# The FFN phase's activation and quantised-input DMA transposes move from the SP queue into the ScalarE instruction stream

A Trainium2 kernel in raw Bass, reviewed for correctness before it was run.

## The reference

~~~python
import numpy as np
import jax
import jax.numpy as jnp
def _softmax(x, axis=-1):
    return jax.nn.softmax(x, axis=axis)
def _gelu(x):
    return jax.nn.gelu(x, approximate=True)
def _silu(x):
    return jax.nn.silu(x)
def _sigmoid(x):
    return jax.nn.sigmoid(x)
def _layernorm(x, axis=-1, eps=1e-05):
    m = jnp.mean(x, axis=axis, keepdims=True)
    v = jnp.var(x, axis=axis, keepdims=True)
    return (x - m) / jnp.sqrt(v + eps)
def _scatter_add(tgt, idx, src, axis=0):
    return tgt.at[idx].add(src)
def _segment_sum(src, seg, n):
    return jax.ops.segment_sum(src, seg, n)
kernel_name = 'mk_xattn_ffn_d1_seqx_r4_d64875'
def setup_inputs(seed: int=0):
    np.random.seed(seed)
    _w = jnp.asarray
    def _rec_inputs():
        import jax
        import jax.numpy as jnp
        _rk = jax.random.key(seed)
        x = -0.000125 + 0.9999 * jax.random.normal(jax.random.fold_in(_rk, 1), (8, 256, 512), jnp.float32)
        _lenS = 256 - jax.random.randint(jax.random.fold_in(_rk, 7), (8,), 0, max(1, 256 // 4) + 1, jnp.int32)
        _lenS2 = 256 - jax.random.randint(jax.random.fold_in(_rk, 8), (8,), 0, max(1, 256 // 4) + 1, jnp.int32)
        _ctx_2048P = jax.random.normal(jax.random.fold_in(_rk, 11), (8, 16, 512), jnp.float32)
        _ctx_2048c = jax.random.dirichlet(jax.random.fold_in(_rk, 511), 0.3 * jnp.ones((16,), jnp.float32), (8, 256))
        _ctx_2048t = jnp.einsum('bsk,bkd->bsd', _ctx_2048c, _ctx_2048P)
        _ctx_2048t = _ctx_2048t * jax.lax.rsqrt(jnp.mean(jnp.square(_ctx_2048t)) + 1e-12) * 0.953939
        ctx_2048 = -1.52775e-05 + 0.999936 * (_ctx_2048t + 0.3 * jax.random.normal(jax.random.fold_in(_rk, 611), (8, 256, 512), jnp.float32))
        _validS = jnp.arange(256)[None, :] < _lenS[:, None]
        _validS2 = jnp.arange(256)[None, :] < _lenS2[:, None]
        _causal = jnp.tril(jnp.ones((256, 256), dtype=bool))
        mask_BxS2_ff1 = jnp.where(jnp.ones((8, 256), dtype=bool), 1.0, 0.0).astype(jnp.float32)
        return (x, ctx_2048, mask_BxS2_ff1)
    x, ctx_2048, mask_BxS2_ff1 = _rec_inputs()
    def _L0_xattn_setup():
        import jax, jax.numpy as jnp
        import numpy as np
        H = 512
        NH = 16
        HD = H // NH
        FD = 64
        key = jax.random.key(seed)
        ks = jax.random.split(key, 12)
        B, S = (4, 1024)
        s = 1.0 / np.sqrt(H)
        sf = 1.0 / np.sqrt(HD)
        return {'query': jax.random.normal(ks[0], (B, S, H), jnp.float32), 'key': jax.random.normal(ks[1], (B, S, H), jnp.float32), 'value': jax.random.normal(ks[2], (B, S, H), jnp.float32), 'attention_mask': jnp.ones((B, S), jnp.float32), 'Wq': jax.random.normal(ks[3], (H, H), jnp.float32) * s, 'bq': jnp.zeros((H,), jnp.float32), 'Wk': jax.random.normal(ks[4], (H, H), jnp.float32) * s, 'bk': jnp.zeros((H,), jnp.float32), 'Wv': jax.random.normal(ks[5], (H, H), jnp.float32) * s, 'bv': jnp.zeros((H,), jnp.float32), 'Wqf': jax.random.normal(ks[6], (FD, HD), jnp.float32) * sf, 'Wkf': jax.random.normal(ks[7], (FD, HD), jnp.float32) * sf, 'Wo': jax.random.normal(ks[8], (H, H), jnp.float32) * s, 'bo': jnp.zeros((H,), jnp.float32)}
    _L0_xattn_all = _L0_xattn_setup()
    _L0_xattn_in = {k: v for k, v in _L0_xattn_all.items() if k in ('Wq', 'bq', 'Wk', 'bk', 'Wv', 'bv', 'Wqf', 'Wkf', 'Wo', 'bo')}
    del _L0_xattn_all
    def _L0_ffn_setup():
        import jax, jax.numpy as jnp
        import numpy as np
        EPS = 1e-05
        LN_EPS = 1e-06
        def activation_quant(x):
            scale = 127.0 / jnp.clip(jnp.max(jnp.abs(x), axis=-1, keepdims=True), EPS, None)
            return jnp.clip(jnp.round(x * scale), -128.0, 127.0) / scale
        def weight_quant(w):
            scale = 1.0 / jnp.clip(jnp.mean(jnp.abs(w)), EPS, None)
            return jnp.clip(jnp.round(w * scale), -1.0, 1.0) / scale
        def bit_linear(x, w):
            xq = x + jax.lax.stop_gradient(activation_quant(x) - x)
            wq = w + jax.lax.stop_gradient(weight_quant(w) - w)
            return jnp.einsum('bsh,oh->bso', xq, wq)
        def subln(x, g):
            var = jnp.mean(jnp.square(x), axis=-1, keepdims=True)
            return x * jax.lax.rsqrt(var + LN_EPS) * g
        key = jax.random.key(seed)
        k1, k2, k3, k4 = jax.random.split(key, 4)
        H, I = (512, 2048)
        B, S = (4, 512)
        return {'x': jax.random.normal(k1, (B, S, H), dtype=jnp.float32), 'w_gate': jax.random.normal(k2, (I, H), dtype=jnp.float32) * 0.02, 'w_up': jax.random.normal(k3, (I, H), dtype=jnp.float32) * 0.02, 'w_down': jax.random.normal(k4, (H, I), dtype=jnp.float32) * 0.02, 'subln_weight': jnp.ones((I,), dtype=jnp.float32)}
    _L0_ffn_all = _L0_ffn_setup()
    _L0_ffn_in = {k: v for k, v in _L0_ffn_all.items() if k in ('w_gate', 'w_up', 'w_down', 'subln_weight')}
    del _L0_ffn_all
    return {'x': x, 'ctx_2048': ctx_2048, 'mask_BxS2_ff1': mask_BxS2_ff1, 'L0_xattn_Wq': _L0_xattn_in['Wq'], 'L0_xattn_bq': _L0_xattn_in['bq'], 'L0_xattn_Wk': _L0_xattn_in['Wk'], 'L0_xattn_bk': _L0_xattn_in['bk'], 'L0_xattn_Wv': _L0_xattn_in['Wv'], 'L0_xattn_bv': _L0_xattn_in['bv'], 'L0_xattn_Wqf': _L0_xattn_in['Wqf'], 'L0_xattn_Wkf': _L0_xattn_in['Wkf'], 'L0_xattn_Wo': _L0_xattn_in['Wo'], 'L0_xattn_bo': _L0_xattn_in['bo'], 'L0_ffn_w_gate': _L0_ffn_in['w_gate'], 'L0_ffn_w_up': _L0_ffn_in['w_up'], 'L0_ffn_w_down': _L0_ffn_in['w_down'], 'L0_ffn_subln_weight': _L0_ffn_in['subln_weight']}
def reference(x, ctx_2048, mask_BxS2_ff1, L0_xattn_Wq, L0_xattn_bq, L0_xattn_Wk, L0_xattn_bk, L0_xattn_Wv, L0_xattn_bv, L0_xattn_Wqf, L0_xattn_Wkf, L0_xattn_Wo, L0_xattn_bo, L0_ffn_w_gate, L0_ffn_w_up, L0_ffn_w_down, L0_ffn_subln_weight):
    import jax
    import jax.numpy as jnp
    def _L0_xattn_ref(query, key, value, attention_mask, Wq, bq, Wk, bk, Wv, bv, Wqf, Wkf, Wo, bo):
        import jax, jax.numpy as jnp
        import numpy as np
        H = 512
        NH = 16
        HD = H // NH
        FD = 64
        B, Sq, _ = query.shape
        Sk = key.shape[1]
        def heads(x, W, b, S):
            return (x @ W.T + b).reshape(B, S, NH, HD).transpose(0, 2, 1, 3)
        q = heads(query, Wq, bq, Sq)
        k = heads(key, Wk, bk, Sk)
        v = heads(value, Wv, bv, Sk)
        q_prime = jax.nn.relu(jnp.einsum('bhnd,fd->bhnf', q, Wqf))
        k_prime = jax.nn.relu(jnp.einsum('bhnd,fd->bhnf', k, Wkf))
        k_prime = k_prime * attention_mask[:, None, :, None]
        kv = jnp.einsum('bhnf,bhne->bhfe', k_prime, v)
        qkv = jnp.einsum('bhmf,bhfe->bhme', q_prime, kv)
        k_sum = jnp.sum(k_prime, axis=2)
        qk_sum = jnp.einsum('bhmf,bhf->bhm', q_prime, k_sum)[..., None]
        out = qkv / (qk_sum + 1e-08)
        out = out.transpose(0, 2, 1, 3).reshape(B, Sq, H)
        return out @ Wo.T + bo
    def _L0_ffn_ref(x, w_gate, w_up, w_down, subln_weight):
        import jax, jax.numpy as jnp
        import numpy as np
        EPS = 1e-05
        LN_EPS = 1e-06
        def activation_quant(x):
            scale = 127.0 / jnp.clip(jnp.max(jnp.abs(x), axis=-1, keepdims=True), EPS, None)
            return jnp.clip(jnp.round(x * scale), -128.0, 127.0) / scale
        def weight_quant(w):
            scale = 1.0 / jnp.clip(jnp.mean(jnp.abs(w)), EPS, None)
            return jnp.clip(jnp.round(w * scale), -1.0, 1.0) / scale
        def bit_linear(x, w):
            xq = x + jax.lax.stop_gradient(activation_quant(x) - x)
            wq = w + jax.lax.stop_gradient(weight_quant(w) - w)
            return jnp.einsum('bsh,oh->bso', xq, wq)
        def subln(x, g):
            var = jnp.mean(jnp.square(x), axis=-1, keepdims=True)
            return x * jax.lax.rsqrt(var + LN_EPS) * g
        gate = bit_linear(x, w_gate)
        up = bit_linear(x, w_up)
        activated = up * jnp.square(jax.nn.relu(gate))
        activated = subln(activated, subln_weight)
        return bit_linear(activated, w_down)
    x = x + _L0_xattn_ref(_layernorm(x, axis=-1), ctx_2048, ctx_2048, mask_BxS2_ff1, L0_xattn_Wq, L0_xattn_bq, L0_xattn_Wk, L0_xattn_bk, L0_xattn_Wv, L0_xattn_bv, L0_xattn_Wqf, L0_xattn_Wkf, L0_xattn_Wo, L0_xattn_bo)
    x = x + _L0_ffn_ref(_layernorm(x, axis=-1), L0_ffn_w_gate, L0_ffn_w_up, L0_ffn_w_down, L0_ffn_subln_weight)
    return x
_drawn_inputs = setup_inputs
def setup_inputs(seed=0):
    import zlib
    import numpy as np
    out = dict(_drawn_inputs(seed))
    spreads = {'L0_xattn_bq': (0.0, 0.502),
     'L0_xattn_bk': (0.0, 0.502),
     'L0_xattn_bv': (0.0, 0.1),
     'L0_xattn_bo': (0.0, 0.1),
     'L0_ffn_subln_weight': (1.0, 0.2)}
    factors = {}
    for name, (base, spread) in spreads.items():
        noise = np.random.default_rng([zlib.crc32(name.encode()), seed]).standard_normal(out[name].shape)
        drawn = base * np.exp(spread * noise) if base else spread * noise
        out[name] = jnp.asarray(drawn.astype(out[name].dtype))
    for name, factor in factors.items():
        out[name] = (out[name] * factor).astype(out[name].dtype)
    return out
~~~

## The kernel before

This version passed the check below.

Parts that the change does not touch are left out, as marked.

~~~python
from contextlib import ExitStack
import concourse.bass as bass
from concourse import mybir
F32 = mybir.dt.float32
F16 = mybir.dt.float16
BF16 = mybir.dt.bfloat16
I16 = mybir.dt.int16
I8 = mybir.dt.int8
ALU = mybir.AluOpType
ACT = mybir.ActivationFunctionType
AX_X = mybir.AxisListType.X
RADD = bass.bass_isa.ReduceOp.add
P = 128
B, S, H = 8, 256, 512
NH, HD, FD, FF = 16, 32, 64, 2048
T = B * S
NT = T // P
GT = 4
G = NT // GT
GN = GT * P
BPG = GN // S
TPB = S // P
KC = H // P
PAIRS = NH // 2
FK = FF // P
NC = 3 * KC
ROUND = 1.5 * 2.0 ** 23
CW = FF // 2
NCH = NC * FF // CW
CPM = NCH // 3
KVW = 2 * HD + 2
W_SCALE = 16.0
F_SCALE = 4.0
KV_DOWN = 2.0 ** -8
DEN_SCALE = W_SCALE * F_SCALE * 4.0
LN_EPS, SUB_EPS, CLIP_EPS, DEN_EPS = 1e-5, 1e-6, 1e-5, 1e-8
ORDER = (
# ... lines 38 to 44 left out
CHUNK_AFTER_ACT = [("F", 7), ("Q", 0), ("K", 0), ("K", 2), ("V", 0), ("T", 0), ("T", 1), ("T", 3)]
CHUNK_AFTER_DVE = [("Q", 0), ("Q", 2), ("K", 1), ("K", 3), ("N", 3), ("V", 2), ("T", 2), ("O", 2)]
WEIGH_AFTER = [("F", 7), ("Q", 0), ("Q", 1), ("Q", 2), ("K", 1), ("K", 2), ("K", 3), ("V", 0),
               ("T", 0), ("T", 1), ("T", 2), ("T", 3)]
STAGES = {
# ... lines 50 to 60 left out
PER = {s: sum(1 for o in ORDER if o[0] == s) for s in STAGES}
# ... lines 62 to 89 left out
def layer_kernel(nc, x, ctxT, maskT, wqT, wkT, wvT, woT, wqfT, wkfT, bqT, bkT, bv, bo, wffn, sublnw, out):
    with ExitStack() as top:
        def keep(name, shape, dt=F32):
            return top.enter_context(nc.sbuf_tensor(name, shape, dt))
        ps = top.enter_context(nc.psum_tensor("ps", [P, 8, 512], F32))
        xs = keep("xs", [P, NT, H])
        tern = keep("tern", [P, NC, FF], BF16)
        xq = keep("xq", [P, NT, H], I8)
        xmax = keep("xmax", [P, NT])
        ident = keep("ident", [P, P])
        identh = keep("identh", [P, P], BF16)
        wmean = keep("wmean", [P, 3])
        ln2 = SecondLN(keep, lambda name: top.enter_context(nc.semaphore(name)), xs, xq, xmax)
# ... lines 103 to 105 left out
def attention(nc, ps, xs, tern, ln2, ident, identh, wmean, x, ctxT, maskT, wqT, wkT, wvT, woT, wqfT, wkfT,
              bqT, bkT, bv, bo, wffn):
    with ExitStack() as ctx:
        def sb(name, shape, dt=F32):
            return ctx.enter_context(nc.sbuf_tensor(name, shape, dt))
        def sem(name):
            return ctx.enter_context(nc.semaphore(name))
# ... lines 113 to 134 left out
        bqk = sb("bqk", [P, 2, KC])
        masks = sb("masks", [P, NT])
        maskh = sb("maskh", [P, NT], F16)
        maskl = sb("maskl", [P, NT], F16)
        st = sb("st", [P, GT, 6])
        mv = sb("mv", [P, GT, 2])
# ... lines 141 to 604 left out
                elif stage == "V":
                    mm = products(ps_bank, [x for c in range(KC) for x in tokens_first("v", (ctxh, ctxl), c, i)])
                elif stage == "O":
                    pe.wait_ge(w_low, 3)
                    pe.wait_ge(drained["T"], g * GT + i + 1)
                    mm = products(ps_bank, [x for c in range(KC) for x in tokens_first("o", (xnTh, xnTl), c, i)])
                elif stage in "XT":
                    if stage == "X":
                        pe.wait_ge(ident_ok, 4)
                        pe.wait_ge(xn_ok, g * GT + i + 1)
                    else:
                        pe.wait_ge(drained["N"], g * 2 * GT + 2 * i + 2)
                    src = xn if stage == "X" else o_tiles
                    for c in range(KC):
                        mm = nc.tensor.transpose(ps_bank[:, c * P:(c + 1) * P], src[:, i % 2, c * P:(c + 1) * P],
                                                 ident[:, :])
                elif stage == "F":
                    t, j = divmod(i, 2)
                    pe.wait_ge(feat_ok, 1)
                    pe.wait_ge(drained["K"], g * KC + 2 * j + 2)
                    for k in range(2):
                        mm = products(ps_bank[:, 256 * k:256 * k + 256], split(
                            [a[:, 2 * j + k, t * P:(t + 1) * P] for a in (qkTh, qkTl)],
                            [f[:, 0, :] for f in (feath, featl)]))
                elif stage == "R":
                    pe.wait_ge(drained["Q"], g * KC + i // 2 + 1)
                    k = i % 2
                    mm = products(ps_bank, split([f[:, 1, k * P:(k + 1) * P] for f in (feath, featl)],
                                                 [a[:, i // 2, :] for a in (qkTh, qkTl)]))
                elif stage == "S":
                    b, j = divmod(i, 2)
                    pe.wait_ge(drained["F"], g * 2 * GT + 2 * TPB * (b + 1))
                    pe.wait_ge(drained["V"], g * GT + TPB * (b + 1))
                    pe.wait_ge(mask_cols, g * 2 + 2)
                    for k in range(4):
                        a = 4 * j + k
                        mm = products(ps_bank[:, KVW * k:KVW * k + 2 * HD + 1], [
                            x for t in range(TPB * b, TPB * b + TPB)
                            for x in split([f[:, t, a * P:(a + 1) * P] for f in kf],
                                           [v[:, t, a, 0:2 * HD + 1] for v in (vh, vl)])])
                elif stage == "N":
                    t, j = divmod(i, 2)
                    pe.wait_ge(kv_split, g + 1)
                    pe.wait_ge(drained["R"], g * PAIRS + 4 * j + 4)
                    for k in range(4):
                        a = 4 * j + k
                        mm = products(ps_bank[:, KVW * k:KVW * k + KVW], split(
                            [f[:, a, t * P:(t + 1) * P] for f in qf], [m[:, t // TPB, a, :] for m in (kvh, kvl)]))
                mm.then_inc(filled[stage], 1)
            for c in range(KC):
                pe.wait_ge(wk_low, c + 1)
                pe.wait_ge(ctx_split, c + 1)
                for m in range(KC):
                    mm = products(ps[:, first_bank("K", m), :], channels_first("k", (ctxh, ctxl), c, m),
                                  c == 0, c == KC - 1)
                    if c == KC - 1:
                        mm.then_inc(filled["K"], 1)
            pe.wait_ge(w_low, 1)
            for t in range(GT):
                products(ps[:, first_bank("V", t), :], [x for c in range(KC) for x in
                         tokens_first("v", (ctxh, ctxl), c, t)]).then_inc(filled["V"], 1)
            for stage, i in ORDER:
                unit(0, stage, i, True, False)
            with pe.Fori(1, G - 1) as g:
                for stage, i in ORDER:
                    unit(g, stage, i, False, False)
            for stage, i in ORDER:
                if stage not in "KV":
                    unit(G - 1, stage, i, False, True)
def mean_and_variance(nc, dve, link, stats, means, var, ready):
    dve.drain()
    for t in range(GT):
        i = nc.vector.bn_aggr(means[:, t, :], stats[:, t, :])
    link(i)
    nc.vector.tensor_scalar(var[:, :], means[:, :, 1], LN_EPS, None, ALU.add).then_inc(ready, 1)
class SecondLN:
    def __init__(self, keep, sem, xs, xq, xmax):
        self.xs, self.xq, self.xmax = xs, xq, xmax
        self.stats = keep("ln2_stats", [P, GT, 6])
        self.means = keep("ln2_means", [P, GT, 2])
        self.var, self.sd = keep("ln2_var", [P, GT]), keep("ln2_sd", [P, GT])
        self.t, self.rstd = keep("ln2_t", [P, GT]), keep("ln2_rstd", [P, GT])
        self.ends = keep("ln2_ends", [P, 2, GT])
        self.qscale = keep("ln2_qscale", [P, GT])
        self.var_ok, self.sd_ok = sem("ln2_var_ok"), sem("ln2_sd_ok")
    def statistics(self, nc, dve, g, o, t):
        dve.drain()
        tile = self.xs[:, bass.ds(g * GT + (o * GT + t), 1), :]
        nc.vector.bn_stats(self.stats[:, t, :], tile)
        nc.vector.tensor_reduce(self.ends[:, 0, t:t + 1], tile, AX_X, ALU.max)
        nc.vector.tensor_reduce(self.ends[:, 1, t:t + 1], tile, AX_X, ALU.min)
    def largest(self, nc, dve, link):
        ends, mean = self.ends, self.means[:, :, 0]
        mean_and_variance(nc, dve, link, self.stats, self.means, self.var, self.var_ok)
        nc.vector.tensor_tensor(ends[:, 0, :], ends[:, 0, :], mean, ALU.subtract)
        link(nc.vector.tensor_tensor(ends[:, 1, :], mean, ends[:, 1, :], ALU.subtract))
        link(nc.vector.tensor_tensor(ends[:, 0, :], ends[:, 0, :], ends[:, 1, :], ALU.max))
    def scale(self, nc, dve, link, g, o):
        ends, q = self.ends, self.qscale
        dve.wait_ge(self.sd_ok, g + (o + 1))
        newton(nc, link, self.sd, self.var, self.t, self.rstd)
        link(nc.vector.tensor_tensor(ends[:, 0, :], ends[:, 0, :], self.rstd[:, :], ALU.mult))
        nc.vector.tensor_scalar(self.xmax[:, bass.ds(g * GT + o * GT, GT)], ends[:, 0, :], CLIP_EPS, None, ALU.max)
        link(nc.vector.tensor_scalar(ends[:, 1, :], ends[:, 0, :], CLIP_EPS, None, ALU.max))
        link(nc.vector.reciprocal(q[:, :], ends[:, 1, :]))
        link(nc.vector.scalar_tensor_tensor(out=q[:, :], in0=q[:, :], scalar=127.0, in1=self.rstd[:, :],
                                            op0=ALU.mult, op1=ALU.mult))
    def quantise(self, nc, link, g, o, tiles):
        for t in tiles:
            at = bass.ds(g * GT + (o * GT + t), 1)
            i = nc.vector.tensor_scalar(self.xq[:, at, :], self.xs[:, at, :], self.means[:, t, 0:1],
                                        self.qscale[:, t:t + 1], ALU.subtract, ALU.mult)
        link(i)
def newton(nc, link, sd, var, t, rstd):
    link(nc.vector.reciprocal(rstd[:, :], sd[:, :]))
    link(nc.vector.tensor_tensor(t[:, :], rstd[:, :], rstd[:, :], ALU.mult))
    link(nc.vector.tensor_tensor(t[:, :], t[:, :], var[:, :], ALU.mult))
    link(nc.vector.tensor_scalar(t[:, :], t[:, :], -0.5, 1.5, ALU.mult, ALU.add))
    link(nc.vector.tensor_tensor(rstd[:, :], rstd[:, :], t[:, :], ALU.mult))
def ffn(nc, ps, xs, tern, xq, xmax, ln2, identh, wmean, sublnw, out):
    with ExitStack() as ctx:
        def sb(name, shape, dt=F32):
            return ctx.enter_context(nc.sbuf_tensor(name, shape, dt))
        def sem(name):
            return ctx.enter_context(nc.semaphore(name))
        NB = FF // 512
        subln = sb("subln", [P, FF])
        xqb = sb("xqb", [P, 2, H], BF16)
        xqT = sb("xqT", [P, 2, KC, P], BF16)
        relu = sb("relu", [P, 2, 512])
        relu2 = sb("relu2", [P, 2, 512])
        acts = sb("acts", [P, 2, FF])
        actg = sb("actg", [P, 2, FF])
        square = sb("square", [P, 2, FF // 2], BF16)
        aq = sb("aq", [P, 2, FF], I16)
        aqTi = sb("aqTi", [P, 2, FK, P], I16)
        aqT = sb("aqT", [P, 2, FK, P], BF16)
        res = sb("res", [P, 2, H])
        cube = sb("cube", [P, NT])
        cube2 = sb("cube2", [P, NT])
        down_scale = sb("down_scale", [P, 1])
        k3 = sb("k3", [P, 1])
        ssq = sb("ssq", [P, 2, 2])
        amax = sb("amax", [P, 2, 2])
        mean2, var, sd = sb("mean2", [P, 1]), sb("var", [P, 1]), sb("sdf", [P, 1])
        nt, rstd, cr = sb("nt", [P, 1]), sb("rstdf", [P, 1]), sb("cr", [P, 1])
        mx, my, inv, qs = sb("mx", [P, 1]), sb("my", [P, 1]), sb("inv", [P, 1]), sb("qs", [P, 1])
        dq = sb("dq", [P, NT])
        subln_in = sem("subln_in")
        xqb_ok, x0_filled, x0_ok = sem("xqb_ok"), sem("x0_filled"), sem("x0_ok")
        xqT_in = [sem(f"xqT_in_{k}") for k in range(2)]
        aqTi_in = [sem(f"aqTi_in_{k}") for k in range(2)]
        G_filled, U_filled, relu_ok, relu2_ok = sem("G_filled"), sem("U_filled"), sem("relu_ok"), sem("relu2_ok")
        acts_ok, actg_ok, ssq_ok = sem("acts_ok"), sem("actg_ok"), sem("ssq_ok")
        var_ok, sd_ok, aq_ok = sem("var_ok"), sem("sd_ok"), sem("aq_ok")
        aqT_ok, D_filled, res_ok = sem("aqT_ok"), sem("D_filled"), sem("res_ok")
        out_done = [sem(f"out_done_{k}") for k in range(2)]
        chain = sem("ffn_chain")
        gate_w = [tern[:, c, :] for c in range(KC)]
        up_w = [tern[:, KC + c, :] for c in range(KC)]
        down_w = tern[:, 2 * KC:3 * KC, :].rearrange("p c (k n) -> p (c k) n", n=H)
        x0_bank = ps[:, 7, 0:H // 2].bitcast(BF16).rearrange("p (c n) -> p c n", c=KC)
        out_dram = out.rearrange("(t p) h -> t p h", p=P)
        PEEL = 4
        def steps(eng, step, link=None, links=0):
            if link:
                link.start()
            for s0 in range(PEEL):
                step(0, s0)
            turns = (NT - PEEL) // 2 - 1
            if link:
                link.end()
            with eng.Fori(0, turns) as i:
                if link:
                    link.start(i, 2 * links, turns)
                step(i, PEEL)
                step(i, PEEL + 1)
                if link:
                    link.end()
            if link:
                link.start()
            for s0 in range(NT - 2, NT + 3):
                step(0, s0)
            if link:
                link.end()
        def counter(i, s0):
            def n(per, count=0):
                return i * (2 * per) + (s0 * per + count)
            return n
        def turned(i, t0):
            return i * 16 + 16 * (t0 // 2 + 1)
        def x_turned(i, t0):
            return i * 16 + 16 * ((t0 + 1) // 2)
        block = ctx.enter_context(nc.Block())
        @block.sync
        def _(sp):
            sp.dma_start(subln[:, :], sublnw.rearrange("(a n) -> a n", a=1).broadcast_to((P, FF)))\
                .then_inc(subln_in, 16)
            def step(i, s0):
                n = counter(i, s0)
                if s0 < NT - 1:
                    if s0 > 0:
                        sp.wait_ge(U_filled, n(NB))
                    sp.wait_ge(xqb_ok, n(1, 2))
                    sp.snap(n(1))
                    sp.dma_start_transpose(xqT[:, (s0 + 1) % 2], xqb[:, (s0 + 1) % 2, :])\
                        .then_inc(xqT_in[(s0 + 1) % 2], 16)
                if 0 < s0 <= NT:
                    if s0 > 2:
                        sp.wait_ge(aqT_ok, n(1, -2))
                    sp.wait_ge(aq_ok, n(1))
                    sp.snap(n(1))
                    sp.dma_start_transpose(aqTi[:, (s0 - 1) % 2], aq[:, (s0 - 1) % 2, :])\
                        .then_inc(aqTi_in[(s0 - 1) % 2], 16)
                if s0 > 2:
                    sp.wait_ge(res_ok, n(1, -2))
                    sp.dma_start(out_dram[bass.ds(n(1, -3), 1)].rearrange("o p h -> (o p) h"),
                                 res[:, (s0 - 3) % 2, :]).then_inc(out_done[(s0 - 3) % 2], 16)
            steps(sp, step)
            for k in range(2):
                sp.wait_ge(out_done[k], 16 * NT // 2)
        @block.gpsimd
        def _(pool):
            def to_bf16(i, s0):
                n = counter(i, s0)
                if s0 == 1:
                    pool.wait_ge(x0_filled, 1)
                if s0 > 1:
                    pool.wait_ge(xqT_in[(s0 - 1) % 2], x_turned(i, s0 - 1))
                nc.gpsimd.tensor_copy(xqb[:, (s0 + 1) % 2, :].unsqueeze(1), xq[:, bass.ds(n(1, 1), 1), :])\
                    .then_inc(xqb_ok, 1)
            nc.gpsimd.tensor_scalar(xqb[:, 0, :], xq[:, 0, :], 1.0, 0.0, ALU.mult, ALU.add).then_inc(xqb_ok, 1)
            pool.wait_ge(subln_in, 16)
            def step(i, s0):
                n = counter(i, s0)
                if s0 < NT - 1:
                    to_bf16(i, s0)
                if s0 >= NT:
                    return
                if s0 > 1:
                    pool.wait_ge(aq_ok, n(1, -1))
                for c in range(NB):
                    q = slice(512 * c, 512 * c + 512)
                    pool.wait_ge(acts_ok, n(NB, c + 1))
                    nc.gpsimd.tensor_tensor(actg[:, s0 % 2, q], acts[:, s0 % 2, q], subln[:, q], ALU.mult)\
                        .then_inc(actg_ok, 1)
            steps(pool, step)
        @block.scalar
        def _(act):
            act.wait_ge(x0_filled, 1)
            nc.scalar.activation(xqT[:, 0], x0_bank, ACT.Copy).then_inc(x0_ok, 1)
            def step(i, s0):
                n = counter(i, s0)
                def quarter(c):
                    act.wait_ge(G_filled, n(NB, c + 1))
                    if s0 > 0 or c >= 2:
                        act.wait_ge(relu2_ok, n(NB, c - 1))
                    nc.scalar.activation(relu[:, c % 2, :], ps[:, c % 2, :], ACT.Relu).then_inc(relu_ok, 1)
                    act.wait_ge(relu_ok, n(NB, c + 1))
                    if s0 > 0 or c >= 2:
                        act.wait_ge(acts_ok, n(NB, c - 1))
                    nc.scalar.activation(relu2[:, c % 2, :], relu[:, c % 2, :], ACT.Square).then_inc(relu2_ok, 1)
                def squares(h):
                    act.wait_ge(acts_ok, n(NB, 2 * h + 2))
                    if s0 > 0:
                        act.wait_ge(ssq_ok, n(2, h - 1))
                    nc.scalar.activation(square[:, h], acts[:, s0 % 2, FF // 2 * h:FF // 2 * h + FF // 2],
                                         ACT.Square, accum_out=ssq[:, s0 % 2, h:h + 1]).then_inc(ssq_ok, 1)
                if s0 < NT:
                    quarter(0)
                if 1 < s0 <= NT + 1:
                    act.wait_ge(aqTi_in[s0 % 2], turned(i, s0 - 2))
                    if s0 > 3:
                        act.wait_ge(D_filled, n(1, -3))
                    nc.scalar.activation(aqT[:, s0 % 2], aqTi[:, s0 % 2], ACT.Copy).then_inc(aqT_ok, 1)
                if s0 < NT:
                    quarter(1)
                    squares(0)
                    quarter(2)
                    quarter(3)
                    squares(1)
                    act.wait_ge(var_ok, n(1, 1))
                    nc.scalar.activation(sd[:, :], var[:, :], ACT.Sqrt).then_inc(sd_ok, 1)
                if s0 == 0:
                    act.wait_ge(ln2.var_ok, G)
                    nc.scalar.activation(ln2.sd[:, :], ln2.var[:, :], ACT.Sqrt).then_inc(ln2.sd_ok, 1)
            steps(act, step)
        @block.vector
        def _(dve):
            link = Chain(dve, chain)
            def cubes(c):
                link(nc.vector.tensor_tensor(cube[:, c], xmax[:, c], xmax[:, c], ALU.mult))
                link(nc.vector.tensor_tensor(cube[:, c], cube[:, c], xmax[:, c], ALU.mult))
                link(nc.vector.tensor_scalar(cube[:, c], cube[:, c], k3[:, 0:1], None, ALU.mult))
                link(nc.vector.tensor_tensor(cube2[:, c], cube[:, c], cube[:, c], ALU.mult))
                link(nc.vector.tensor_scalar(cube2[:, c], cube2[:, c], 1.0 / FF, None, ALU.mult))
            link.start()
            link(nc.vector.tensor_tensor(k3[:, :], wmean[:, 0:1], wmean[:, 0:1], ALU.mult))
            link(nc.vector.tensor_scalar(k3[:, :], k3[:, :], wmean[:, 1:2], 127.0 ** -3, ALU.mult, ALU.mult))
            nc.vector.tensor_scalar(down_scale[:, :], wmean[:, 2:3], 1.0 / 127.0, None, ALU.mult)
            cubes(slice(0, NT - GT))
            ln2.statistics(nc, dve, 0, G - 1, 2)
            ln2.statistics(nc, dve, 0, G - 1, 3)
            link.end()
            def step(i, s0):
                n = counter(i, s0)
                k = s0 % 2
                def multiply(c):
                    dve.wait_ge(relu2_ok, n(NB, c + 1))
                    dve.wait_ge(U_filled, n(NB, c + 1))
                    nc.vector.tensor_tensor(acts[:, k, 512 * c:512 * c + 512], relu2[:, c % 2, :],
                                            ps[:, 2 + c, :], ALU.mult).then_inc(acts_ok, 1)
                def largest(h):
                    dve.wait_ge(actg_ok, n(NB, 2 * h + 2))
                    return nc.vector.tensor_reduce(amax[:, k, h:h + 1],
                                                   actg[:, k, FF // 2 * h:FF // 2 * h + FF // 2], AX_X,
                                                   ALU.max, apply_absolute_value=True)
                if s0 < NT:
                    multiply(0)
                if 0 < s0 <= NT:
                    if s0 > 2:
                        dve.wait_ge(aqTi_in[1 - k], turned(i, s0 - 3))
                    nc.vector.tensor_scalar(aq[:, 1 - k, :], actg[:, 1 - k, :], qs[:, 0:1], None, ALU.mult)\
                        .then_inc(aq_ok, 1)
                if s0 < NT:
                    multiply(1)
                if s0 > 2:
                    dve.wait_ge(D_filled, n(1, -2))
                    if s0 > 4:
                        dve.wait_ge(out_done[1 - k], i * 16 + 16 * ((s0 - 3) // 2))
                    nc.vector.scalar_tensor_tensor(out=res[:, 1 - k:2 - k, :], in0=ps[:, 7 - k, :].unsqueeze(1),
                                                   scalar=dq[:, bass.ds(n(1, -3), 1)],
                                                   in1=xs[:, bass.ds(n(1, -3), 1), :],
                                                   op0=ALU.mult, op1=ALU.add).then_inc(res_ok, 1)
                if s0 >= NT:
                    return
                if s0 == 0:
                    ln2.largest(nc, dve, link)
                if s0 == 1:
                    ln2.scale(nc, dve, link, 0, G - 1)
                if s0 == 2:
                    ln2.quantise(nc, link, 0, G - 1, range(GT))
                if s0 == 3:
                    cubes(slice(NT - GT, NT))
                multiply(2)
                largest(0)
                multiply(3)
                dve.wait_ge(ssq_ok, n(2, 2))
                col = bass.ds(n(1), 1)
                link(nc.vector.tensor_scalar(mean2[:, :], ssq[:, k, 0:1], ssq[:, k, 1:2], None, ALU.add))
                nc.vector.tensor_scalar(var[:, :], mean2[:, :], cube2[:, col], SUB_EPS, ALU.mult, ALU.add)\
                    .then_inc(var_ok, 1)
                link(largest(1))
                nc.vector.tensor_tensor(mx[:, :], amax[:, k, 0:1], amax[:, k, 1:2], ALU.max)
                dve.wait_ge(sd_ok, n(1, 1))
                link(nc.vector.reciprocal(rstd[:, :], sd[:, :]))
                link(nc.vector.scalar_tensor_tensor(out=nt[:, :], in0=rstd[:, :], scalar=rstd[:, 0:1],
                                                    in1=var[:, :], op0=ALU.mult, op1=ALU.mult))
                link(nc.vector.tensor_scalar(nt[:, :], nt[:, :], -0.5, 1.5, ALU.mult, ALU.add))
                link(nc.vector.scalar_tensor_tensor(out=cr[:, :], in0=nt[:, :], scalar=rstd[:, 0:1],
                                                    in1=cube[:, col], op0=ALU.mult, op1=ALU.mult))
                link(nc.vector.tensor_scalar(my[:, :], mx[:, :], cr[:, 0:1], CLIP_EPS, ALU.mult, ALU.max))
                nc.vector.tensor_tensor(dq[:, col], my[:, :], down_scale[:, :], ALU.mult)
                link(nc.vector.reciprocal(inv[:, :], my[:, :]))
                link(nc.vector.tensor_scalar(qs[:, :], inv[:, :], 127.0, cr[:, 0:1], ALU.mult, ALU.mult))
            steps(dve, step, link, 9)
        @block.tensor
        def _(pe):
            pe.wait_ge(xqb_ok, 1)
            for c in range(KC):
                mm = nc.tensor.transpose(x0_bank[:, c, :], xqb[:, 0, c * P:(c + 1) * P], identh[:, :])
            mm.then_inc(x0_filled, 1)
            def step(i, s0):
                n = counter(i, s0)
                def gate_up(c):
                    if s0 == 0:
                        pe.wait_ge(x0_ok, 1)
                    else:
                        pe.wait_ge(xqT_in[s0 % 2], x_turned(i, s0))
                    for weights, b, free, back, fill in ((gate_w, c % 2, relu_ok, 2, G_filled),
                                                         (up_w, 2 + c, acts_ok, NB, U_filled)):
                        if s0 > 0 or c >= back:
                            pe.wait_ge(free, n(NB, c + 1 - back))
                        for k in range(KC):
                            mm = nc.tensor.matmul(ps[:, b, :], xqT[:, s0 % 2, k, :],
                                                  weights[k][:, 512 * c:512 * c + 512], start=(k == 0),
                                                  stop=(k == KC - 1))
                        mm.then_inc(fill, 1)
                if s0 < NT:
                    gate_up(0)
                    gate_up(1)
                if s0 > 2:
                    if s0 > 4:
                        pe.wait_ge(res_ok, n(1, -4))
                    pe.wait_ge(aqT_ok, n(1, -2))
                    for k in range(FK):
                        mm = nc.tensor.matmul(ps[:, 6 + (s0 - 3) % 2, :], aqT[:, (s0 - 3) % 2, k, :],
                                              down_w[:, k, :], start=(k == 0), stop=(k == FK - 1))
                    mm.then_inc(D_filled, 1)
                if s0 < NT:
                    gate_up(2)
                    gate_up(3)
            steps(pe, step)
def kernel(**inputs):
    import numpy as np
    import concourse.bacc as bacc
    from concourse.bass_utils import run_bass_kernel_spmd
    a = {k.removeprefix("L0_xattn_").removeprefix("L0_ffn_"): np.asarray(v) for k, v in inputs.items()}
    def cols(v):
        return np.ascontiguousarray(v.reshape(-1, P).T)
    def blocks(w):
        return w.reshape(KC, P, FF // CW, CW).transpose(0, 2, 1, 3).reshape(CPM, P, CW)
    down = a["w_down"].T.reshape(KC, FK // KC, P, H).transpose(0, 2, 1, 3).reshape(KC * P, FF)
    arrays = {
        "x": a["x"].reshape(T, H),
        "ctxT": a["ctx_2048"].reshape(T, H).T,
        "maskT": cols(a["mask_BxS2_ff1"].reshape(T)),
        "wqT": a["Wq"].T, "wkT": a["Wk"].T, "wvT": a["Wv"].T, "woT": a["Wo"].T,
        "wqfT": a["Wqf"].T, "wkfT": a["Wkf"].T,
        "bqT": cols(a["bq"]), "bkT": cols(a["bk"]), "bv": a["bv"], "bo": a["bo"],
        "wffn": np.concatenate([blocks(a["w_gate"].T), blocks(a["w_up"].T), blocks(down)]),
        "sublnw": a["subln_weight"],
    }
    arrays = {k: np.ascontiguousarray(v) for k, v in arrays.items()}
    nc = bacc.Bacc("TRN2", target_bir_lowering=False, num_devices=1)
    aps = {k: nc.dram_tensor(f"in_{k}", v.shape, F32, kind="ExternalInput").ap() for k, v in arrays.items()}
    out = nc.dram_tensor("out", (T, H), F32, kind="ExternalOutput").ap()
    layer_kernel(nc, out=out, **aps)
    r = run_bass_kernel_spmd(nc, [{f"in_{k}": v for k, v in arrays.items()}], core_ids=[0])
    return r.results[0]["out"].reshape(B, S, H)
~~~

## The change

The FFN phase transposes two things per token tile by DMA: the quantised input `xqb` into `xqT`, and the quantised activations `aq` into `aqTi`. The change issues both from ScalarE's own queue, placed between its quarters and its sum of squares, and leaves SP with only the `subln` load and the output stores. Waits, buffers and semaphores stay as they were. An output store waiting on `res_ok` therefore no longer sits in front of the next transpose, and both kinds of transpose still share one queue.

~~~diff
--- before.py
+++ after.py
@@ -801,22 +801,8 @@
             sp.dma_start(subln[:, :], sublnw.rearrange("(a n) -> a n", a=1).broadcast_to((P, FF)))\
                 .then_inc(subln_in, 16)
             def step(i, s0):
                 n = counter(i, s0)
-                if s0 < NT - 1:
-                    if s0 > 0:
-                        sp.wait_ge(U_filled, n(NB))
-                    sp.wait_ge(xqb_ok, n(1, 2))
-                    sp.snap(n(1))
-                    sp.dma_start_transpose(xqT[:, (s0 + 1) % 2], xqb[:, (s0 + 1) % 2, :])\
-                        .then_inc(xqT_in[(s0 + 1) % 2], 16)
-                if 0 < s0 <= NT:
-                    if s0 > 2:
-                        sp.wait_ge(aqT_ok, n(1, -2))
-                    sp.wait_ge(aq_ok, n(1))
-                    sp.snap(n(1))
-                    sp.dma_start_transpose(aqTi[:, (s0 - 1) % 2], aq[:, (s0 - 1) % 2, :])\
-                        .then_inc(aqTi_in[(s0 - 1) % 2], 16)
                 if s0 > 2:
                     sp.wait_ge(res_ok, n(1, -2))
                     sp.dma_start(out_dram[bass.ds(n(1, -3), 1)].rearrange("o p h -> (o p) h"),
                                  res[:, (s0 - 3) % 2, :]).then_inc(out_done[(s0 - 3) % 2], 16)
@@ -878,9 +864,25 @@
                         act.wait_ge(D_filled, n(1, -3))
                     nc.scalar.activation(aqT[:, s0 % 2], aqTi[:, s0 % 2], ACT.Copy).then_inc(aqT_ok, 1)
                 if s0 < NT:
                     quarter(1)
+                if s0 < NT - 1:
+                    if s0 > 0:
+                        act.wait_ge(U_filled, n(NB))
+                    act.wait_ge(xqb_ok, n(1, 2))
+                    act.snap(n(1))
+                    act.dma_start_transpose(xqT[:, (s0 + 1) % 2], xqb[:, (s0 + 1) % 2, :])\
+                        .then_inc(xqT_in[(s0 + 1) % 2], 16)
+                if s0 < NT:
                     squares(0)
+                if 0 < s0 <= NT:
+                    if s0 > 2:
+                        act.wait_ge(aqT_ok, n(1, -2))
+                    act.wait_ge(aq_ok, n(1))
+                    act.snap(n(1))
+                    act.dma_start_transpose(aqTi[:, (s0 - 1) % 2], aq[:, (s0 - 1) % 2, :])\
+                        .then_inc(aqTi_in[(s0 - 1) % 2], 16)
+                if s0 < NT:
                     quarter(2)
                     quarter(3)
                     squares(1)
                     act.wait_ge(var_ok, n(1, 1))
~~~

## The check

The check is the build for the chip, then a run in the instruction-level simulator with its race detector on. The run must end, and the outputs must be finite and agree with the reference within bounds. The ways it can end:

A. it passes
B. a data race: two accesses to the same memory (SBUF, PSUM or DRAM) that nothing orders, a PSUM bank conflict among them
C. a semaphore race: a wait that different increments can meet, or an increment or clear that is not ordered with a wait and can change what the wait sees
D. deadlock or hang: instructions wait on each other for ever, whether the build finds the cycle, the simulator stops, or the run times out
E. NaN or inf turns up in an output or on the way
F. wrong values: finite, but they differ from the reference by more than the check allows
G. a read of memory that was never written or still holds another tile's data, or an access out of bounds
H. the build refuses the kernel: no space, an operand or instruction that the hardware rules do not allow, or a check of the builder such as low-precision accumulation
I. the chip stops the program with an error

## The review, before the run

**Deadlock.** This is the main risk, because ACT now blocks in order on waits that SP used to absorb. ACT at step s runs: quarter(0), the `aqT` copy, quarter(1), x transpose, squares(0), aq transpose, quarters 2 and 3, squares(1), sqrt.

- `act.wait_ge(U_filled, n(NB))` needs 4s, which is PE's step s-1. Quarter(1) of step s has already waited for G fill 4s+2, which PE issues later.
- `act.wait_ge(xqb_ok, n(1, 2))` needs s+2.
  - Pool's first conversion gives 1 and `to_bf16` of step s gives s+2.
  - That conversion follows Pool's step s-1, which needs `acts_ok` 4s. DVE reaches this from relu2 4s, ACT's quarter(3) of step s-1.
  - It also needs the transpose of tile s-1, which ACT issued at step s-2.
  - At s=0 it has only the `subln` load ahead of it.
- `act.wait_ge(aq_ok, n(1))` needs s. DVE writes `aq` between `multiply(0)` and `multiply(1)`, and squares(0) has already waited for `acts_ok` 4s+2. DVE's own wait there is for tile s-3's transpose, issued at step s-2.
- `act.wait_ge(aqT_ok, n(1, -2))` needs s-2. The copy at step s-1 brings the count to s-2.
- The copy at step s waits for `aqTi` of tile s-2, issued at step s-1. Its `D_filled` s-3 comes from PE's step s-1, which needs `aqT_ok` s-3 from ACT's step s-2.
- PE's `gate_up(0)` at step s needs tile s's transpose, issued at ACT's step s-1.

Every dependence points backwards in ACT's stream, so there is no cycle.

**Ends of the loop.** Steps 0–3 are peeled, five turns cover 4–13, and the tail runs 14–18.
- The x transposes run for s = 0..14, giving tiles 1..15.
- The aq transposes run for s = 1..16, giving tiles 0..15.
- At s=16 the quarters are skipped, but the separate `if 0 < s0 <= NT` still issues tile 15. Step 17 waits for `turned(0, 15)` = 128, which is eight odd tiles times 16.

**Buffer reuse.**
- `xqT`: the transpose at step s overwrites the tile s-1 buffer, and `U_filled` 4s says PE has finished with it. At s=1 this also covers ACT's `x0_bank` copy into `xqT[0]`, through `x0_ok` and PE.
- `xqb`: Pool waits on `xqT_in` before rewriting, and on `x0_filled` at s=1.
- `aqTi`: the old reader is an ACT activation. Being on the same engine is not enough for a DMA, but the explicit `aqT_ok` wait is kept.
- `aq`: DVE waits on `aqTi_in[1 - k]` before rewriting.
- `res`: SP still waits on `res_ok`, and DVE still waits on `out_done`.

**Orders lost through SP.** An x transpose used to follow the previous output store. No reader depends on that: PSUM banks 6/7 have their own `res_ok` n(1,-4) wait, and `res` has `out_done`.

**Semaphores.** `xqT_in` and `aqTi_in` remain split by parity. Tile t+2's transpose is issued only after a consumer waited for tile t's full count, by `U_filled` and `aqT_ok` respectively. Two DMAs therefore never count on one semaphore at once. The newly waited semaphores each have a single incrementing engine.

**Queue rules.** The Trainium skill, "DMA: Bandwidth & Descriptors", allows the plain transpose from SP or ACT and forbids two transposing streams in flight together. Both transposes moved, so one stream remains, and SP's stores are ordinary copies. Dtypes stay two bytes wide, and shapes are unchanged.

**Build.** `act.snap(n(1))` carries over the `sp.snap` pattern, with `act.Fori`'s own index. SP's loop still holds its dynamic store.

**Numerics.** No arithmetic changes. The likely cost is time, as ACT now stalls on Pool's conversion.

**Least trust.** The x transpose's `xqb_ok` wait after quarter(1), because it ties ACT to Pool in mid-step. The trace above closes it.

A 88%, B 3%, C 2%, D 3%, E 0.5%, F 1%, G 0.5%, H 1.5%, I 0.5%.

Forecast: A.

## The result

The version failed with a data race.

~~~text
RaceCondition: Single-core race (core 0)
WRITE(res) without proper synchronization with prior op READ(res) that updates out_done_1 to 16, but this WRITE only waited on out_done_1 >= 0. The prior op is SDMA packets on HWDGE queue of SP (qSPDynamicHW) engines 0,1,2,3,4,5,6,7,8,9,10,11,12,13,14,15 (#74 on engine 0).
Prior Instruction I-3864 :  SP DMACopy out=[dt.float32@out_set:R[SP_tmp_3862][[512, 128], [1, 512]], R64[SP_bcreg1_lo:SP_bcreg1_hi]] in=[dt.float32@res_set+512:[[1024, 128], [1, 512]], R64[SP_bcreg1_lo:SP_bcreg1_hi]] queue=qSPDynamicHW mode=Copy oob_is_err=True cce_op=AluOpType.bypass single_packet=False ant_dge_precooked=True  update:S[out_done_1]+=16
Current Instruction I-4658 : DVE TensorScalarPtr out=[dt.float32@res_set+512:[[1024, 128], [1, 512]]] in=[dt.float32@ps_set+3584:[[4096, 128], [1, 512]], dt.float32@dq_set:R[DVE_tmp_4663][[16, 128], [1, 1]], dt.float32@xs_set:R[DVE_tmp_4669][[8192, 128], [1, 512]]] op0=AluOpType.mult reverse0=False op1=AluOpType.add reverse1=False apply_transpose=False is_tensor_scalar_addr=False is_scalar_tensor_tensor=True is_tensor_tensor_scan=False negate_second_output=False  update:S[res_ok]++1
~~~

## The repair

A later version passed the same check. Against the failing version:

~~~diff
--- before.py
+++ after.py
@@ -759,19 +759,19 @@
         var_ok, sd_ok, aq_ok = sem("var_ok"), sem("sd_ok"), sem("aq_ok")
         aqT_ok, D_filled, res_ok = sem("aqT_ok"), sem("D_filled"), sem("res_ok")
         out_done = [sem(f"out_done_{k}") for k in range(2)]
         chain = sem("ffn_chain")
         gate_w = [tern[:, c, :] for c in range(KC)]
         up_w = [tern[:, KC + c, :] for c in range(KC)]
         down_w = tern[:, 2 * KC:3 * KC, :].rearrange("p c (k n) -> p (c k) n", n=H)
         x0_bank = ps[:, 7, 0:H // 2].bitcast(BF16).rearrange("p (c n) -> p c n", c=KC)
         out_dram = out.rearrange("(t p) h -> t p h", p=P)
-        PEEL = 4
+        PEEL = 6
         def steps(eng, step, link=None, links=0):
             if link:
                 link.start()
             for s0 in range(PEEL):
                 step(0, s0)
             turns = (NT - PEEL) // 2 - 1
             if link:
                 link.end()
             with eng.Fori(0, turns) as i:
@@ -852,39 +852,38 @@
                     nc.scalar.activation(relu2[:, c % 2, :], relu[:, c % 2, :], ACT.Square).then_inc(relu2_ok, 1)
                 def squares(h):
                     act.wait_ge(acts_ok, n(NB, 2 * h + 2))
                     if s0 > 0:
                         act.wait_ge(ssq_ok, n(2, h - 1))
                     nc.scalar.activation(square[:, h], acts[:, s0 % 2, FF // 2 * h:FF // 2 * h + FF // 2],
                                          ACT.Square, accum_out=ssq[:, s0 % 2, h:h + 1]).then_inc(ssq_ok, 1)
                 if s0 < NT:
                     quarter(0)
+                    quarter(1)
+                if s0 < NT - 1 and s0 > 0:
+                    act.wait_ge(U_filled, n(NB))
+                if s0 < NT - 1:
+                    act.wait_ge(xqb_ok, n(1, 2))
+                if s0 < NT:
+                    squares(0)
+                if s0 < NT - 1:
+                    act.dma_start_transpose(xqT[:, (s0 + 1) % 2], xqb[:, (s0 + 1) % 2, :])\
+                        .then_inc(xqT_in[(s0 + 1) % 2], 16)
+                if 0 < s0 <= NT:
+                    act.wait_ge(aq_ok, n(1))
+                if 2 < s0 <= NT:
+                    act.wait_ge(aqT_ok, n(1, -2))
                 if 1 < s0 <= NT + 1:
                     act.wait_ge(aqTi_in[s0 % 2], turned(i, s0 - 2))
                     if s0 > 3:
                         act.wait_ge(D_filled, n(1, -3))
                     nc.scalar.activation(aqT[:, s0 % 2], aqTi[:, s0 % 2], ACT.Copy).then_inc(aqT_ok, 1)
-                if s0 < NT:
-                    quarter(1)
-                if s0 < NT - 1:
-                    if s0 > 0:
-                        act.wait_ge(U_filled, n(NB))
-                    act.wait_ge(xqb_ok, n(1, 2))
-                    act.snap(n(1))
-                    act.dma_start_transpose(xqT[:, (s0 + 1) % 2], xqb[:, (s0 + 1) % 2, :])\
-                        .then_inc(xqT_in[(s0 + 1) % 2], 16)
-                if s0 < NT:
-                    squares(0)
                 if 0 < s0 <= NT:
-                    if s0 > 2:
-                        act.wait_ge(aqT_ok, n(1, -2))
-                    act.wait_ge(aq_ok, n(1))
-                    act.snap(n(1))
                     act.dma_start_transpose(aqTi[:, (s0 - 1) % 2], aq[:, (s0 - 1) % 2, :])\
                         .then_inc(aqTi_in[(s0 - 1) % 2], 16)
                 if s0 < NT:
                     quarter(2)
                     quarter(3)
                     squares(1)
                     act.wait_ge(var_ok, n(1, 1))
                     nc.scalar.activation(sd[:, :], var[:, :], ACT.Sqrt).then_inc(sd_ok, 1)
                 if s0 == 0:
~~~

## Which parts matter

Each of these was run through the same check:

- only the part of the repair at lines 768 to 768 (from `PEEL = 4`) of the failing version: passed the check
- only the part of the repair at lines 861 to 861 (from `if 1 < s0 <= NT + 1:`) of the failing version: failed with a data race ("PsumBankConflict: PSUM bank conflict (core 0): Activation READ(ps) and the earlier PE WRITE(ps) both use PSUM bank 1, partitions 0-31, and nothing orders them: the earlier instruction is PE instruction #1984 and engine Activation is only synchronized with PE instructions through #1972. Two engines may not access one 2048-byte PSUM bank within the same 32-partition quadrant at the same time, reads included and whether or not their bytes overlap (here partitions 0-127 on PE and 0-127 on Activation): the bank is one single-ported RAM per partition and the h")
- only the part of the repair at lines 866 to 881 (from `if s0 < NT:`) of the failing version: deadlocked ("DeadlockException: Deadlock detected! / simulate(): machine quiescent with 14 timeline(s) still parked — deadlock: /   core 0 I-3847: parked on SemWait { wait: SyncWait { sync_type: semaphore, id: 194, ant_name: Some("res_ok"), wait_mode: sem_ge_imm, wait_value: Some(1), wait_reg: None }, receive_overhead_ns: 0 }")

## Why

The fault is a missing wait on `out_done[1]`. A Python condition decides whether that wait is built, and the loop body is always built with the same `s0`.

With `PEEL = 4`, `steps` peels steps 0 to 3. It then builds the loop body once, as `step(i, PEEL)` and `step(i, PEEL + 1)`, so `s0` is 4 and 5. There are (16 - 4) // 2 - 1 = 5 trips, covering steps 4 to 13.

In the DVE step, the wait before the write to `res` stands under `if s0 > 4:`. For the half built with `s0 = 5` the wait exists and guards slot 0. For the half built with `s0 = 4` it is never emitted, on any trip. That half runs as steps 4, 6, 8, 10 and 12 and writes slot `1 - k` = 1 with tiles 1, 3, 5, 7 and 9. Only step 4 may go without the wait, as the first use of the slot.

The message fits this:
- The writer's output is `res_set+512`, slot 1. Its input is `ps_set+3584`, bank 7, which is `7 - k` with k = 0.
- The earlier read takes `out_done_1` to 16, so it is the first store from slot 1: tile 1, at step 4, trip 0.
- The next write to the slot is tile 3 at step 6, trip 1.
- DVE has waited for `out_done_1 >= 0`, which means not at all. Its first built wait on that semaphore is in the tail, at `s0 = 14`.

The hole was already in the version that passed. There, SP issued the store of tile 1 at step 4 and the x transpose of tile 6 at step 5, on the same queue. PE waits for that transpose before `gate_up(0)` of step 6. DVE's `multiply(0)` of step 6 waits for `U_filled`, and only then does DVE write `res`.

So the later DMA's completion stood in for the store's. By the Trainium skill's page "DMA: Bandwidth & Descriptors", a later completion within one queue of one engine implies that earlier reads there have finished. Moving the transposes to ACT left only the `subln` load and the stores on SP's queue and cut that path. This account of why the old version passed is read from the code; no run isolates it.

`PEEL = 6` removes the fault, and alone it passed the check. The body is now built with `s0` 6 and 7, for four trips covering steps 6 to 13. At `s0 = 6` the wait is `i * 16 + 16 * (3 // 2)`, which is 16 at step 6, 32 at step 8, and so on: the store of the tile two before. This is a cure, since DVE now waits for the store's own completion.

The same change emits PE's `pe.wait_ge(res_ok, n(1, -4))` in the even half, which was also under `if s0 > 4:`. That hole was covered: `gate_up(0)` of step s waits for `acts_ok` 4s - 3, which DVE raises at step s - 1, after reading the bank at step s - 2.

The reordering on ACT and the dropped `act.snap` lines were not needed to remove the race. Their two halves failed alone as halves of a move. The first duplicates `quarter(1)`, which fits the conflict on PSUM bank 1. The second deletes `quarter(1)` and `squares(0)`, which fits the deadlock. Neither result says anything against the failing version's ACT order.

By reading, another repair of this race would be `if s0 > 3:` around the DVE wait (not run). It gives 0 at step 4 and 16 at step 6.

Not settled: what the ACT reordering gains.

## On a chip

It could do harm: nothing would hold DVE's write of tile 3 until the store of tile 1 had read `res` slot 1, so a late store could send another tile's rows to `out` with no error. This rests on the code and on the skill's DMA page, which makes the completion semaphore the ordering to rely on. No chip run is shown, and two steps of slack may hide the fault most of the time.

## The review in hindsight

The review stood at the right place. Under "Orders lost through SP" it saw that "An x transpose used to follow the previous output store" and dismissed it with "No reader depends on that", because "`res` has `out_done`". Under buffer reuse it had already said "DVE still waits on `out_done`".

It took the wait to exist on every step without expanding `if s0 > 4:` for the `s0` values used to build the body. It had the numbers at hand, "Steps 0–3 are peeled, five turns cover 4–13", but treated the step as a running value. In `step(i, PEEL)` the `s0` stays 4 on all five trips, so the condition is false on all of them. The same holds for the PE `res_ok` wait it cited as protection for banks 6/7, though another wait covers that one.

Writing out the DVE body for `s0 = 4` and asking what step 6 waits for before writing slot 1 would have shown the hole. The deadlock trace and semaphore counts were not contradicted: with only `PEEL` changed, the same ACT order passed.

## What to carry to other kernels

When DMAs move from one queue to another, list the orders the old queue gave for free, and for each find the explicit wait that replaces it in the code as built. In a loop with a peeled prologue, evaluate every Python `if` on the step number with the constants used to build the body. A first-use exemption that is true there drops the wait on every later trip. Here, peeling far enough that all such exemptions fall outside the loop passed the check.
